# Multi-head attention with residual, then a top-k mixture-of-experts feed-forward layer

A Trainium2 kernel in raw Bass, and a series of changes to it. Each change is traced through the code, then its result is given.

The attention part loops over 8 batches of 64 units each: eight steps (four quads of heads by two query halves) of eight key chunks. In a unit the tensor engine writes four score tiles into the three-bank ring `st_bank`, the scalar engine puts their exponentials into `probs`, and `pv` accumulates into `o_bank`. Score tiles for the row maxima of the step two ahead pass through the ring `sm_bank` and are reduced by the vector engine, while projections, transposes and output products take turns in `job_bank` at the units that `JOBS` names. The SP queue moves data between buffers, and the Pool engine normalises, divides and adds the residual. The expert part starts inside the last batch and allocates its PSUM banks anew as `y_bank`, `g_bank` and `u_bank`; explicit semaphore counts order everything between engines.

## The inputs

The reference program's inputs, by name, type and shape:

~~~text
L0_attn_query: float32 [8, 1024, 256]
L0_attn_mask: int32 [2, 512]
L0_attn_q_w: float32 [256, 256]
L0_attn_q_b: float32 [256]
L0_attn_k_w: float32 [256, 256]
L0_attn_k_b: float32 [256]
L0_attn_v_w: float32 [256, 256]
L0_attn_v_b: float32 [256]
L0_attn_out_w: float32 [256, 256]
L0_attn_out_b: float32 [256]
L0_ffn_gate_w: float32 [16, 256]
L0_ffn_w_gate: float32 [16, 256, 128]
L0_ffn_w_up: float32 [16, 256, 128]
L0_ffn_w_down: float32 [16, 128, 256]
L0_ffn_sw_gate: float32 [256, 128]
L0_ffn_sw_up: float32 [256, 128]
L0_ffn_sw_down: float32 [128, 256]
~~~

## The kernel

This version passes the check below. Parts that the changes do not touch are left out, as marked.

~~~python
import concourse.bass as bass
from concourse import mybir
from contextlib import ExitStack
BATCHES, SEQ, D = 8, 1024, 256
HEADS = 16
DH = D // HEADS
CH = 128
CHUNKS = SEQ // CH
HALF = SEQ // 2
HC = HALF // CH
KD = D // 128
QUADS = HEADS // 4
STEPS = 2 * QUADS
UNITS = STEPS * CHUNKS
RING = 3
VW = 2 * DH
EXPERTS, HID, TOPK = 16, 128, 8
ALL_E = EXPERTS + 1
TOKENS = BATCHES * SEQ
GROUP = 512
GROUPS = TOKENS // GROUP
EPS = 1e-5
RSQRT_SEED = 0x5F3759DF
RECIP_SEED = 0x7EF311C7
# ... lines 25 to 27 left out
ALU = mybir.AluOpType
ACT = mybir.ActivationFunctionType
AX_X = mybir.AxisListType.X
PARTS = [(0, 0), (1, 0), (0, 1)]
JOBS = {
# ... lines 33 to 42 left out
X_STATS = {0: 0, 2: 1, 5: 2, 6: 3, 7: 4, 8: 5, 9: 6, 10: 7}
A_STATS = {14: (0, 0), 15: (0, 1), 17: (0, 2), 20: (0, 3), 30: (1, 0), 32: (1, 1), 36: (1, 2), 38: (1, 3)}
SPLITS = {39: (0, 0, 0), 46: (0, 1, 0), 3: (-1, 0, 1), 11: (-1, 1, 1)}
RECIPS = {27: (0, 0, 0), 35: (0, 1, 0), 59: (0, 0, 1), 4: (-1, 1, 1)}
SEEDS = {16: "x", 21: "a0", 40: "a1"}
FIRST_JOBS = [("XT", i) for i in range(4)] + [("QK", i) for i in range(8)]
PER_BATCH = {"XT": 4, "QK": 8, "V": 4, "SH": 8, "OP": 4}
def skipped(job, first, last):
    kind, off, i, part = job
    return off == -1 and first or off == 1 and last or last and kind == "SH" and i == STEPS
# ... lines 53 to 55 left out
def both_stages(nc, x, x1, wq, wk, wv, wo, biases, ob, ident_dram, out, comb_dram, gate_w, w_gate, w_up, w_down,
# ... lines 57 to 60 left out
    GC = GROUP // CH
    WC = 3 * D
    ctx = ExitStack()
    with ctx:
        def sb(name, shape, dt=F32):
            return ctx.enter_context(nc.sbuf_tensor(name, shape, dt))
        def sem(name):
            return ctx.enter_context(nc.semaphore(name))
        ident = sb("ident", [128, 128])
        def region():
            return nc.sbuf_base
# ... lines 72 to 123 left out
        with ExitStack() as banks:
            def pb(name, shape):
                return banks.enter_context(nc.psum_tensor(name, shape, F32))
# ... lines 127 to 130 left out
        with ExitStack() as banks:
            y_bank = banks.enter_context(nc.psum_tensor("y_bank", [128, GC, D], F32))
            u_last = banks.enter_context(nc.psum_tensor("u_bank1", [128, GROUP], F32))
            g_bank = [banks.enter_context(nc.psum_tensor(f"g_bank{i}", [128, GROUP], F32)) for i in range(2)]
            u_bank = [banks.enter_context(nc.psum_tensor("u_bank0", [128, GROUP], F32)), u_last]
        first_bank = [job_bank, o_bank]
        passed = {e: sem(f"passed_{e}") for e in ("dve", "pool", "sp")}
        const_loaded = sem("const_loaded")
        stacks_set = sem("stacks_set")
        bias_set = sem("bias_set")
        weights_split = sem("weights_split")
        x_loaded = sem("x_loaded")
        x_normed = sem("x_normed")
# ... lines 144 to 153 left out
        x1_stored = sem("x1_stored")
        stack_loaded = [sem(f"stack_loaded{q}") for q in range(QUADS)]
        v_copied = sem("v_copied")
        st_ready = sem("st_ready")
        exp_done = sem("exp_done")
        pv_done = sem("pv_done")
        smax_ready = sem("smax_ready")
        smax_read = sem("smax_read")
        row_max_ready = sem("row_max_ready")
        gathered = sem("gathered")
        recip_begun = sem("recip_begun")
        recip_chain = sem("recip_chain")
        two_set = sem("two_set")
# ... lines 167 to 177 left out
        def seed_no(chain, B):
            return seed_order.index((chain, B))
        def nth(kind, B, i):
            return B * PER_BATCH[kind] + (i + 1)
        GATHER_INC = 16 * 2 * 4
        def split_no(B, f, k):
            return 4 * B + 2 * k + f
        STACK_INC = 16 * (4 * 3 + 2)
        def over(place, used, name, shape, dt=F32):
            return nc.alloc_sbuf_tensor_at(name, shape, dt, offset=place + used)
        W_BYTES = 4 * ALL_E * WC
# ... lines 189 to 199 left out
        K = 1024
# ... lines 201 to 227 left out
        E = {n: sem(n) for n in names}
# ... lines 229 to 231 left out
        LN = GC + 12
        ROUTE = 1 + 2 * GC + 4
        LAST = BATCHES - 1
        EARLY = 12
        def lg4(part):
            return job_bank[:, 0:GC * 2 * EXPERTS].rearrange("p (c w e) -> p c w e", c=GC, w=2)[:, :, part, :]
        block = ctx.enter_context(nc.Block())
        @block.sync
        def _(sp):
# ... lines 241 to 250 left out
            def load_stack(B, q, first):
                m = q // 2
                sp.wait_ge(job_read["QK"], nth("QK", B, 4 * m + 3))
                if not first:
                    sp.wait_ge(st_ready, 4 * (UNITS * (B - 1) + 16 * (q + 1)))
                for j in range(4):
                    h, p, base = 4 * q + j, j // 2, 64 * (j % 2)
                    src = slice(DH * (h % 8), DH * (h % 8) + DH)
                    for rows, pair in ((0, slice(0, 4, 2)), (16, slice(1, 3)), (48, slice(0, 4, 3))):
                        sp.dma_start(qk_stack[q][base + rows:base + rows + DH, p, :, :].bitcast(F32),
                                     projected(B, m)[src, pair, :].bitcast(F32)).then_inc(stack_loaded[q], 16)
                for base in (0, 64):
                    sp.dma_start(qk_stack[q][base + 32:base + 33, :, 0, :].bitcast(F32),
                                 qk_stack[q][base + 33:base + 34, :, 0, :].bitcast(F32)).then_inc(stack_loaded[q], 16)
            def load_shift(B, s):
                q, f = (s // 2) % QUADS, s % 2
                sp.wait_ge(job_read["SH"], nth("SH", B, s))
                for j in range(4):
                    row = 64 * (j % 2) + 32
                    sp.dma_start(q_stack[q][j // 2][row:row + 1, f * HALF:(f + 1) * HALF].bitcast(F32),
                                 shift_row[f][HC * j:HC * (j + 1), :].bitcast(F32)).then_inc(shift_loaded, 16)
            def gather(B, s):
                q, f = s // 2, s % 2
                if q % 2 == 0 and B + q > 0:
                    sp.wait_ge(ctx_split, split_no(B, f, 0) + 1 if q else split_no(B - 1, f, 1) + 1)
                sp.wait_ge(o_stored, STEPS * B + s + 1)
                for j in range(4):
                    to = 64 * (q % 2) + DH * j
                    sp.dma_start(o_part[f][to:to + DH, :], o_sb[32 * j:32 * j + DH, :]).then_inc(gathered, 16)
                    sp.dma_start(sum_part[f][to:to + DH, :], o_sb[32 * j + DH:32 * j + 2 * DH, :]).then_inc(gathered, 16)
            def load_residual(B, f):
                wait_apart(sp, x1_stored, 16 * (2 * B + f + 1), passed["sp"])
                sp.dma_start(x_res[:, :, :], xv[:, bass.ds(B * CHUNKS + f * HC, HC), :]).then_inc(res_loaded, 16)
            def store_x1(B, f):
                wait_apart(sp, x1_ready, 2 * B + f + 2, passed["sp"])
                sp.dma_start(x1v[:, bass.ds(B * CHUNKS + f * HC, HC), :], x_res[:, :, :]).then_inc(x1_stored, 16)
            sp.sem_inc(x1_stored, 16)
            for q in range(QUADS):
# ... lines 289 to 293 left out
            def load_w(e):
                if e in (0, 6, 12):
                    sp.wait_ge(st_ready, 4 * (UNITS * LAST + 16 * (e // 6 + 1)))
                    sp.wait_ge(pv_done, UNITS * LAST + 16)
                if e < EXPERTS:
                    parts = (w_gate[e], w_up[e], w_down[e])
# ... lines 300 to 306 left out
                sp.dma_start(r[:, 2 * D:3 * D], parts[2]).then_inc(w_loaded[e], 16)
            def f_load_x(g):
                sp.wait_ge(x1_stored, 16 * (g + 2))
                if g == 0:
                    sp.wait_ge(v_copied, QUADS * BATCHES)
                sp.dma_start(fx_in[:, :, :], x1v[:, bass.ds(g * GC, GC), :]).then_inc(E["f_x_loaded"], 16)
            def store_comb(g):
                wait_apart(sp, E["cbT_read"], g + 1, f_passed["sp"])
                sp.dma_start(comb_dram[:, bass.ds(g * GROUP, GROUP)], combT[:, :]).then_inc(E["comb_stored"], 16)
            def load_cb(g, e):
                if e == 0:
                    wait_apart(sp, E["comb_stored"], 16 * (g + 1), f_passed["sp"])
                    if g == 0:
                        sp.wait_ge(st_ready, 4 * UNITS * BATCHES)
                n = EXPERTS * g + e
                if not (isinstance(n, int) and n < 4):
# ... lines 323 to 325 left out
            def load_res(g):
                wait_apart(sp, E["out_stored"], 16 * (g + 1), f_passed["sp"])
                if g == 0:
                    sp.wait_ge(ctx_split, 4 * BATCHES)
                sp.dma_start(fx_res[:, :, :], x1v[:, bass.ds(g * GC, GC), :]).then_inc(E["f_res_loaded"], 16)
            def store_out(g):
                wait_apart(sp, E["out_ready"], g + 2, f_passed["sp"])
                sp.dma_start(outv[:, bass.ds(g * GC, GC), :], fx_res[:, :, :]).then_inc(E["out_stored"], 16)
            sp.sem_inc(E["out_stored"], 16)
            def batch(b, first, last, next_last):
                if not first:
                    gather(b - 1, 7)
                    load_residual(b - 1, 0)
                load_shift(b, 1)
                if not first:
                    load_stack(b, 2, False)
                    load_stack(b, 3, False)
                for s in range(3):
                    gather(b, s)
                    load_shift(b, s + 2)
                    if last and s == 1:
                        f_load_x(0)
                        sp.dma_start(gate_raw[:, :], gate_w).then_inc(E["f_const_loaded"], 16)
                        for e in range(6):
                            load_w(e)
                if not first:
                    store_x1(b - 1, 0)
                    load_residual(b - 1, 1)
                if not (last or next_last):
# ... lines 355 to 412 left out
            store_out(GROUPS - 1)
            sp.wait_ge(E["out_stored"], 16 * (GROUPS + 1))
        @block.tensor
        def _(pe):
            mm = nc.tensor.matmul
            before = []
            def st(U, s, kc, j, new_step):
                q, f, p, e, tile = s // 2, s % 2, j // 2, j % 2, 4 * U + j
                if new_step is not None:
                    pe.wait_ge(shift_loaded, 64 * (new_step + 1))
                if tile >= RING:
                    pe.wait_ge(exp_done, tile - RING + 1)
                rows = slice(64 * e, 64 * e + 64)
                mm(st_bank[tile % RING][:, :], k_stack[q][p][rows, kc * CH:(kc + 1) * CH],
                   q_stack[q][p][rows, f * HALF:(f + 1) * HALF], start=True, stop=True).then_inc(st_ready, 1)
            def smax(S, s, kc, half, e):
                q, f = s // 2, s % 2
                p, c = kc // HC, kc % HC
                tok = f * HALF + c * CH
                n = 32 * S + 4 * kc + 2 * half + e
                if n >= RING:
                    pe.wait_ge(smax_read, n - RING + 1)
                rows = slice(64 * e, 64 * e + 64)
                mm(sm_bank[n % RING][:, :], q_stack[q][p][rows, tok:tok + CH],
                   k_stack[q][p][rows, half * HALF:(half + 1) * HALF], start=True, stop=True).then_inc(smax_ready, 1)
            def pv(U, S, s, kc):
                q = s // 2
                if kc == 0 and not (isinstance(S, int) and S == 0):
                    pe.wait_ge(o_stored, S)
                pe.wait_ge(exp_done, 4 * U + 4)
                for j in range(4):
                    last = mm(o_bank[32 * j:32 * j + 32, :], v_quad[q][:, kc, VW * j:VW * j + 32],
                              probs[0 if kc % 2 == 0 else 1][:, j, :], start=(kc == 0), stop=(kc == CHUNKS - 1))
                last.then_inc(pv_done, 1)
            def job(kind, B, i, part=None, job_bank=job_bank, banks=1, before=before):
                if part != 1:
                    if len(before) == banks:
                        pe.wait_ge(*before.pop(0))
                    before.append((job_read[kind], nth(kind, B, i)))
                parts = (0, 1) if part is None else (part,)
                if kind == "XT":
                    half, k = i // 2, i % 2
                    pe.wait_ge(x_normed, B * CHUNKS + HC * (half + 1))
                    for c in range(HC):
                        last = nc.tensor.transpose(job_bank[:, c * CH:(c + 1) * CH],
                                                   x_in[:, half * HC + c, k * 128:(k + 1) * 128], ident[:, :])
                elif kind == "QK":
                    m, half, n = i // 4, i // 2 % 2, "qk"[i % 2]
                    if part != 1:
                        pe.wait_ge(job_read["XT"], nth("XT", B, 2 * half + 1))
                    for k in parts:
                        for t, (a, w) in enumerate(PARTS):
                            last = mm(job_bank[:, :], w_parts[n][w][:, k, m * 128:(m + 1) * 128],
                                      xT[a][:, k, half * HALF:(half + 1) * HALF],
                                      start=(k == 0 and t == 0), stop=(k == KD - 1 and t == len(PARTS) - 1))
                elif kind == "V":
                    if part != 1:
                        pe.wait_ge(job_read["XT"], nth("XT", B, 3))
                    steps = [(k, a, w) for k in range(KD) for a, w in PARTS]
                    for c in [2 * i + n for n in parts]:
                        for t, (k, a, w) in enumerate(steps):
                            last = mm(job_bank[:, (c % 2) * D:(c % 2 + 1) * D], xT[a][:, k, c * CH:(c + 1) * CH],
                                      w_parts["v"][w][:, k, :], start=(t == 0), stop=(t == len(steps) - 1))
                elif kind == "SH":
                    pe.wait_ge(row_max_ready, nth("SH", B, i))
                    last = nc.tensor.transpose(job_bank[0:4 * HC, 0:CH], row_max[:, :], ident[:, :])
                else:
                    f, h = i // 2, i % 2
                    if part != 1:
                        pe.wait_ge(ctx_split, split_no(B, f, 1) + 1)
                    steps = [(k, a, w) for k in range(KD) for a, w in PARTS]
                    for c in [2 * h + n for n in parts]:
                        for t, (k, a, w) in enumerate(steps):
                            last = mm(job_bank[:, (c % 2) * D:(c % 2 + 1) * D], cT[f][a][:, k, c * CH:(c + 1) * CH],
                                      w_parts["o"][w][:, k, :], start=(t == 0), stop=(t == len(steps) - 1))
                if part != 0:
                    last.then_inc(job_ready[kind], 1)
            READ = {"XT": "xT_read", "LG": "lg_read", "CB": "cbT_read", "GT": "gT_read"}
            NTH = {"XT": KD, "LG": 1, "CB": 1, "GT": KD}
# ... lines 492 to 522 left out
            def gu(g, par, e, first):
                n = ALL_E * g + e
                if first and e < EARLY:
                    pe.wait_ge(E["w_split"], e + 1)
                elif first:
                    pe.wait_ge(E["w_split_late"], e - EARLY + 1)
                if n == 0:
                    pe.wait_ge(smax_read, 4 * UNITS * BATCHES)
                if n == 1:
                    pe.wait_ge(exp_done, 4 * UNITS * BATCHES)
                if e == 0:
                    pe.wait_ge(E["xT_read"], KD * (g + 1))
                if not (isinstance(n, int) and n < 2):
                    pe.wait_ge(E["gated_done"], n - 1)
                i = (e + par) % 2
                steps = [(k, a, b) for k in range(KD) for a, b in PARTS]
                for bank, col in ((g_bank[i], 0), (u_bank[i], D)):
                    for t, (k, a, b) in enumerate(steps):
                        last = mm(bank[:, :], w_exp[b][:, e, col + k * HID:col + (k + 1) * HID], fxT[par][a][:, k, :],
                                  start=(t == 0), stop=(t == len(steps) - 1))
                last.then_inc(E["gu_ready"], 1)
# ... lines 544 to 561 left out
            for n, (kind, i) in enumerate(FIRST_JOBS):
                if (kind, i) == ("QK", 0):
                    pe.wait_ge(weights_split, 9)
                job(kind, 0, i, job_bank=first_bank[n % 2], banks=2)
            pe.wait_ge(job_read["QK"], nth("QK", 0, 7))
            before.clear()
            pe.wait_ge(stack_loaded[0], STACK_INC)
            for S in range(2):
                for n in range(4 * CHUNKS):
                    smax(S, S, n // 4, n // 2 % 2, n % 2)
                if S == 0:
                    job("SH", 0, 0)
            for i in range(4):
                job("V", 0, i, job_bank=first_bank[(i + 1) % 2], banks=2)
            before.pop(0)
            for j in range(RING):
                st(0, 0, 0, j, 0)
            def batch(b, first, last):
                for u in range(UNITS):
                    s, kc = u // CHUNKS, u % CHUNKS
                    U, S = UNITS * b + u, STEPS * b + s
                    maxima = s + 2 < STEPS or not last
                    if kc == 0 and s % 2 == 0:
                        if maxima:
                            B2 = b if s < 6 else b + 1
                            pe.wait_ge(stack_loaded[(s // 2 + 1) % QUADS], STACK_INC * (B2 + 1))
                        pe.wait_ge(v_copied, QUADS * b + s // 2 + 1)
                    def maximum(half, e):
                        if maxima:
                            smax(S + 2, (s + 2) % STEPS, kc, half, e)
                    def scores(j):
                        if u + 1 < UNITS:
                            st(U + 1, (u + 1) // CHUNKS, (u + 1) % CHUNKS, j, S + 1 if kc == CHUNKS - 1 else None)
                        elif not last:
                            st(U + 1, 0, 0, j, S + 1)
                    if u == 0 and first:
                        st(U, s, kc, 3, None)
                    scores(0)
                    scores(1)
                    maximum(0, 0)
                    if last and u == UNITS - 1:
                        gu(0, 0, 0, True)
                    pv(U, S, s, kc)
                    maximum(0, 1)
                    scores(2)
                    maximum(1, 0)
                    scores(3)
                    if u in JOBS and not skipped(JOBS[u], first, last):
                        kind, off, i, part = JOBS[u]
                        job(kind, b + off, i, part)
                    maximum(1, 1)
                    if last:
                        if u in (45, 47):
                            gate_transposed((u - 45) // 2)
                        if u in (50, 52):
                            xt(0, 0, (u - 50) // 2)
                        if u == 54:
# ... lines 619 to 643 left out
        def _(act):
            def job(kind, B, i, job_bank=job_bank):
                act.wait_ge(job_ready[kind], nth(kind, B, i))
                if kind == "XT":
                    half, k = i // 2, i % 2
                    if not (isinstance(B, int) and B == 0):
                        act.wait_ge(job_ready["V"], nth("V", B - 1, 3))
                    nc.scalar.activation(xT[0][:, k, half * HALF:(half + 1) * HALF], job_bank[:, :],
                                         ACT.Identity).then_inc(job_hi["XT"], 1)
                elif kind == "QK":
                    m, n = i // 4, i % 2
                    if B > 0 and i % 4 == 0:
                        for q in ((2, 3) if m == 0 else (0, 1)):
                            act.wait_ge(stack_loaded[q], STACK_INC * (B + m))
                    nc.scalar.activation(half_of(B, i, 0), job_bank[:, :],
                                         ACT.Identity, bias=bias[:, n, m:m + 1]).then_inc(job_hi["QK"], 1)
                elif kind == "V":
                    if i == 0 and not (isinstance(B, int) and B == 0):
                        act.wait_ge(v_copied, QUADS * B)
                    nc.scalar.activation(v_stage[:, 2 * i:2 * i + 2, :, :],
                                         job_bank[:, :].rearrange("p (c h d) -> p c h d", c=2, h=HEADS),
                                         ACT.Copy).then_inc(job_read["V"], 1)
                elif kind == "OP":
                    f, h = i // 2, i % 2
                    if h == 0 and B > 0:
                        act.wait_ge(x1_ready, 2 * B + f)
                    nc.scalar.activation(attn_out[f][:, 2 * h:2 * h + 2, :],
                                         job_bank[:, :].rearrange("p (c d) -> p c d", c=2),
                                         ACT.Copy).then_inc(job_read["OP"], 1)
            act.wait_ge(weights_split, 9)
            act.wait_ge(bias_set, 2)
# ... lines 675 to 678 left out
            def store_o(S):
                act.wait_ge(pv_done, CHUNKS * S)
                if S > 1:
                    act.wait_ge(gathered, GATHER_INC * (S - 1))
                nc.scalar.activation(o_sb[:, :], o_bank[:, :], ACT.Copy).then_inc(o_stored, 1)
            def split_hi(B, f, k):
                act.wait_ge(divided, split_no(B, f, k) + 1)
                if B > 0:
                    act.wait_ge(job_ready["OP"], nth("OP", B - 1, 2 * f + 1))
                nc.scalar.activation(cT[f][0][:, k, :], o_part[f][:, :], ACT.Identity,
                                     bias=bias[:, 2, k:k + 1]).then_inc(ctx_hi, 1)
            a_ = nc.scalar.activation
            def weight_hi(e):
                if e == 0:
                    for q in (2, 3):
                        act.wait_ge(stack_loaded[q], STACK_INC * BATCHES)
                act.wait_ge(w_loaded[e], 48)
                a_(w_exp[0][:, e, :], f_w_raw[:, e, :], ACT.Copy).then_inc(E["w_hi_ready"], 1)
            def xt_hi(g, par, k):
# ... lines 698 to 700 left out
                a_(fxT[par][0][:, k, :], job_bank[:, :], ACT.Identity).then_inc(E["xT_hi_ready"], 1)
            def squares(g, c):
                act.wait_ge(E["f_x_normed"], GC * (g + 1))
                if c == 0 and not (isinstance(g, int) and g == 0):
# ... lines 705 to 716 left out
            def tanh(g):
                act.wait_ge(E["lg_read"], g + 1)
                if not (isinstance(g, int) and g == 0):
                    act.wait_ge(E["route_chain"], ROUTE * g)
                a_(scores[:, :, :], logits[:, :, :], ACT.Tanh, scale=0.5).then_inc(E["tanh_ready"], 1)
            def silu(g, par, e):
                n = ALL_E * g + e
# ... lines 724 to 743 left out
            def gate_squares():
                act.wait_ge(E["f_const_loaded"], 16)
                a_(x_sq[0:EXPERTS, :], gate_raw[:, :], ACT.Square, accum_out=gate_n[:, 0:1]).then_inc(E["gate_sq_ready"], 1)
            def gT_hi(k):
                act.wait_ge(E["gT_ready"], k + 1)
                a_(gT[0][:, k, :], job_bank[:, 0:EXPERTS], ACT.Identity).then_inc(E["gT_hi"], 1)
            def batch(b, first, last):
                for u in range(UNITS):
                    s, kc = u // CHUNKS, u % CHUNKS
                    U, S = UNITS * b + u, STEPS * b + s
                    for j in range(4):
                        act.wait_ge(st_ready, 4 * U + j + 1)
                        if j == 0 and U == 0:
                            act.wait_ge(stack_loaded[2], STACK_INC)
                            act.wait_ge(stack_loaded[3], STACK_INC)
                        if j == 0 and U >= 2:
                            act.wait_ge(pv_done, U - 1)
                        nc.scalar.activation(probs[kc % 2][:, j, :], st_bank[(4 * U + j) % RING][:, :],
                                             ACT.Exp).then_inc(exp_done, 1)
                    if kc == 0 and not (first and s == 0):
                        store_o(S)
                    if u - 1 in JOBS and not skipped(JOBS[u - 1], first, last):
                        kind, off, i, part = JOBS[u - 1]
                        if kind in ("XT", "QK", "V", "OP") and part != 0:
                            job(kind, b + off, i)
                    if u in SPLITS and not (first and SPLITS[u][0]):
                        off, f, k = SPLITS[u]
                        split_hi(b + off, f, k)
                    if last:
                        if u in (21, 23, 25, 27, 29, 31):
                            weight_hi((u - 21) // 2)
                        if u in (37, 38, 40, 41, 42, 43):
                            weight_hi({37: 6, 38: 7, 40: 8, 41: 9, 42: 10, 43: 11}[u])
                        if u == 22:
                            gate_squares()
                        if u in (44, 45, 47, 48):
                            squares(0, {44: 0, 45: 1, 47: 2, 48: 3}[u])
                        if u in (46, 48):
                            gT_hi((u - 46) // 2)
                        if u in (51, 53):
                            xt_hi(0, 0, (u - 51) // 2)
                        if u == 55:
                            small_logits(0)
# ... lines 787 to 817 left out
        def _(dve):
            v = nc.vector
            def ln_x_stats(B, c):
                if c == 0:
                    dve.wait_ge(x_loaded, 16 * (B + 1))
                    if B > 0:
                        dve.wait_ge(x_normed, CHUNKS * B)
                v.bn_stats(stats[:, c, :], x_in[:, c, :]).then_inc(stats_x_done, 1)
            def ln_x_aggr(B, c):
                wait_apart(dve, stats_x_done, CHUNKS * B + c + 1, passed["dve"])
                v.bn_aggr(mv_x[:, c, :], stats[:, c, :]).then_inc(mean_x_ready, 1)
            def ln_a_stats(B, f, c):
                wait_apart(dve, op_biased, PER_BATCH["OP"] * B + 2 * f + c // 2 + 1, passed["dve"])
                if B > 0 and c == 0:
                    dve.wait_ge(x1_ready, 2 * B + f)
# ... lines 833 to 836 left out
            def seed(n, var, mv, dst):
                v.tensor_scalar(var, mv, EPS, None, ALU.add).then_inc(seed_chain, 1)
                dve.wait_ge(seed_chain, 3 * n + 1)
                v.tensor_scalar(dst.bitcast(I32), var.bitcast(I32), 1, None,
                                ALU.logical_shift_right).then_inc(seed_chain, 1)
                dve.wait_ge(seed_chain, 3 * n + 2)
                v.tensor_scalar(dst.bitcast(I32), dst.bitcast(I32), -1, RSQRT_SEED, ALU.mult,
                                ALU.add).then_inc(seed_chain, 1)
            def seed_x(B):
                dve.wait_ge(mean_x_ready, CHUNKS * (B + 1))
                seed(seed_no("x", B), var_x[:, :], mv_x[:, :, 1], rstd_x[:, :])
            def seed_a(B, f):
                dve.wait_ge(mean_a_ready, HC * (2 * B + f + 1))
                seed(seed_no(f"a{f}", B), var_a[f][:, :], mv_a[f][:, :, 1], rstd_a[f][:, :])
            def reduce(S, s, kc, half):
                f = s % 2
                p, c = kc // HC, kc % HC
                for e in range(2):
                    n = 32 * S + 4 * kc + 2 * half + e
                    dve.wait_ge(smax_ready, n + 1)
                    v.reduce_max(score_max[f][:, HC * (2 * p + e) + c, half:half + 1], sm_bank[n % RING][:, :],
                                 AX_X).then_inc(smax_read, 1)
            def combine_maxima(S, f):
                dve.wait_ge(smax_read, 32 * (S + 1))
                if not (isinstance(S, int) and S == 0):
                    dve.wait_ge(job_ready["SH"], S)
                v.tensor_tensor(row_max[:, :], score_max[f][:, :, 0], score_max[f][:, :, 1],
                                ALU.max).then_inc(row_max_ready, 1)
            def job(kind, B, i, job_bank=job_bank):
                if kind in ("XT", "QK"):
                    dve.wait_ge(job_hi[kind], nth(kind, B, i))
                    if kind == "XT":
                        half, k = i // 2, i % 2
                        at = (slice(None), k, slice(half * HALF, (half + 1) * HALF))
                        v.tensor_tensor(xT[1][at], job_bank[:, :], xT[0][at].bitcast(F32),
                                        ALU.subtract).then_inc(job_read[kind], 1)
                    else:
                        m, n = i // 4, i % 2
                        v.scalar_tensor_tensor(half_of(B, i, 1), job_bank[:, :], bias[:, n, m:m + 1],
                                               half_of(B, i, 0).bitcast(F32), ALU.add,
                                               ALU.subtract).then_inc(job_read[kind], 1)
                    return
                if kind in ("V", "OP"):
                    return
                dve.wait_ge(job_ready[kind], nth(kind, B, i))
                if kind == "SH":
                    f = i % 2
                    S = STEPS * B + i
                    if not (isinstance(S, int) and S < 2):
                        dve.wait_ge(shift_loaded, 64 * (S - 1))
                    v.tensor_scalar(shift_row[f][:, :], job_bank[0:4 * HC, 0:CH], -1.0, None,
                                    ALU.mult).then_inc(job_read["SH"], 1)
            def sum_recip(B, f, k):
                dve.wait_ge(gathered, GATHER_INC * (STEPS * B + 4 * k + 2 + f + 1))
                n = split_no(B, f, k)
                if n:
# ... lines 893 to 899 left out
            def weight_lo(e):
                dve.wait_ge(E["w_hi_ready"], e + 1)
                v.tensor_tensor(w_exp[1][:, e, :], f_w_raw[:, e, :], w_exp[0][:, e, :].bitcast(F32),
                                ALU.subtract).then_inc(E["w_split_late"], 1)
            def rsqrt_step(n, dst, var_, source, guard, tmp, chain, base):
# ... lines 905 to 918 left out
                ins.then_inc(chain, 1)
            def ln_stats(g, first_group, chunks):
                dve.wait_ge(E["f_x_loaded"], 16 * (g + 1))
                if not first_group:
                    dve.wait_ge(E["f_x_normed"], GC * g)
                for c in chunks:
                    v.bn_stats(f_stats[:, c, :], fx_in[:, c, :]).then_inc(E["ln_chain"], 1)
                for c in chunks:
                    wait_apart(dve, E["ln_chain"], LN * g + c + 1, f_passed["dve"])
                    v.bn_aggr(f_mv[:, c, :], f_stats[:, c, :]).then_inc(E["f_mean_ready"], 1)
            def ln_rstd(g, n):
                if n == 0:
                    dve.wait_ge(E["f_mean_ready"], GC * (g + 1))
                rsqrt_step(n, f_rstd[:, :], f_var[:, :], f_mv[:, :, 1], (EPS, ALU.add), f_newton[:, :],
                           E["ln_chain"], LN * g + GC)
# ... lines 934 to 1010 left out
            def y_rstd(g, n):
                if n == 0:
                    dve.wait_ge(E["y_mean_ready"], GC * (g + 1))
                rsqrt_step(n, rstd_y[:, :], var_y[:, :], mv_y[:, :, 1], (EPS, ALU.add), newton_y[:, :],
                           E["y_chain"], LN * g + GC)
            def gate_step(n):
                if n == 0:
                    dve.wait_ge(E["gate_sq_ready"], 1)
                if n < 12:
                    rsqrt_step(n, gate_n[:, 1:2], gate_n[:, 0:1], gate_n[:, 0:1], (1e-24, ALU.max), gate_n[:, 2:3],
                               E["gate_chain"], 0)
                else:
                    dve.wait_ge(E["gate_chain"], 12)
                    v.tensor_scalar(gate_raw[:, :], gate_raw[:, :], gate_n[:, 1:2], None, ALU.mult).then_inc(E["gate_ready"], 1)
            def gT_lo(k):
                dve.wait_ge(E["gT_hi"], k + 1)
                v.tensor_tensor(gT[1][:, k, :], job_bank[:, 0:EXPERTS], gT[0][:, k, :].bitcast(F32),
                                ALU.subtract).then_inc(E["gT_read"], 1)
            def group_0(u):
                if 24 <= u < 28:
                    ln_stats(0, True, (u - 24,))
                if 28 <= u < 32:
                    for n in range(3):
                        ln_rstd(0, 3 * (u - 28) + n)
                if 32 <= u < 36:
                    for n in range(3):
                        gate_step(3 * (u - 32) + n)
                if u == 36:
                    gate_step(12)
                if u in (47, 49):
                    gT_lo((u - 47) // 2)
                if u in (50, 51):
                    for n in range(6):
                        norm_step(0, 6 * (u - 50) + n)
                if u in (52, 54):
                    xt_lo(0, 0, (u - 52) // 2)
                if u == 56:
                    sum_logits(0)
                    scale_logits(0)
                if u == 57:
                    dve.wait_ge(st_ready, 4 * (UNITS * LAST + 48))
                    for n in range(6):
                        route_step(0, n)
# ... lines 1054 to 1063 left out
            dve.wait_ge(const_loaded, 16 * 8)
            v.tensor_scalar(scaled[:, :, :], w_raw["q"], DH ** -0.5, None, ALU.mult).then_inc(weights_split, 1)
            v.tensor_scalar(bias[:, 0, :], bias_raw[:, 0, :], DH ** -0.5, None, ALU.mult).then_inc(bias_set, 1)
            v.tensor_copy(bias[:, 1:3, :], bias_raw[:, 1:3, :]).then_inc(bias_set, 1)
            dve.wait_ge(bias_set, 2)
# ... lines 1069 to 1085 left out
            def batch(b, first, last):
                for u in range(UNITS):
                    s, kc = u // CHUNKS, u % CHUNKS
                    S = STEPS * b + s
                    maxima = s + 2 < STEPS or not last
                    if kc == 0 and not (last and s == STEPS - 1):
                        combine_maxima(S + 1, (s + 1) % 2)
                    if u - 1 in JOBS and not skipped(JOBS[u - 1], first, last):
                        kind, off, i, part = JOBS[u - 1]
                        if part != 0:
                            job(kind, b + off, i)
                    if maxima:
                        reduce(S + 2, (s + 2) % STEPS, kc, 0)
                    if u in SPLITS and not (first and SPLITS[u][0]):
                        off, f, k = SPLITS[u]
                        split_lo(b + off, f, k)
                    if u in RECIPS and not (first and RECIPS[u][0]):
                        off, f, k = RECIPS[u]
                        sum_recip(b + off, f, k)
# ... lines 1105 to 1177 left out
        def _(pool):
# ... lines 1179 to 1197 left out
            def norm_x(B):
                rsqrt(seed_no("x", B), rstd_x[:, :], var_x[:, :], newton[:, :])
                for c in range(CHUNKS):
                    g.tensor_scalar(x_in[:, c, :], x_in[:, c, :], mv_x[:, c, 0:1], rstd_x[:, c:c + 1],
                                    ALU.subtract, ALU.mult).then_inc(x_normed, 1)
            def add_bias(B, f):
                for h in range(2):
                    wait_apart(pool, job_read["OP"], nth("OP", B, 2 * f + h), passed["pool"])
                    at = attn_out[f][:, 2 * h:2 * h + 2, :]
                    g.tensor_tensor(at, at, out_bias[:, :, :], ALU.add).then_inc(op_biased, 1)
            def divide(B, f, k):
                n = split_no(B, f, k)
                wait_apart(pool, recip_begun, n + 1, passed["pool"])
                for i in range(3):
                    if i:
                        pool.wait_ge(recip_chain, 9 * n + 3 * i)
                    g.tensor_tensor(recip_tmp[:, :], sum_part[f][:, :], recip[:, :], ALU.mult).then_inc(recip_chain, 1)
                    pool.wait_ge(recip_chain, 9 * n + 3 * i + 1)
                    g.tensor_tensor(recip_tmp[:, :], two[:, :].to_broadcast([128, HALF]), recip_tmp[:, :],
                                    ALU.subtract).then_inc(recip_chain, 1)
                    pool.wait_ge(recip_chain, 9 * n + 3 * i + 2)
                    g.tensor_tensor(recip[:, :], recip[:, :], recip_tmp[:, :], ALU.mult).then_inc(recip_chain, 1)
                wait_apart(pool, recip_chain, 9 * (n + 1), passed["pool"])
                g.tensor_tensor(o_part[f][:, :], o_part[f][:, :], recip[:, :], ALU.mult).then_inc(divided, 1)
            def copy_v(B, q, first):
                wait_apart(pool, job_read["V"], nth("V", B, 3), passed["pool"])
                if not first:
                    wait_apart(pool, pv_done, UNITS * (B - 1) + 16 * (q + 1), passed["pool"])
                g.tensor_copy(v_quad[q][:, :, :].rearrange("p c (h w) -> p c h w", h=4)[:, :, :, 0:DH],
                              v_stage[:, :, 4 * q:4 * q + 4, :]).then_inc(v_copied, 1)
            def residual(B, f):
                H = 2 * B + f
                rsqrt(seed_no(f"a{f}", B), rstd_a[f][:, :], var_a[f][:, :], newton_a[f][:, :])
                for c in range(HC):
                    g.tensor_scalar(attn_out[f][:, c, :], attn_out[f][:, c, :], mv_a[f][:, c, 0:1], rstd_a[f][:, c:c + 1],
                                    ALU.subtract, ALU.mult).then_inc(pool_chain, 1)
                wait_apart(pool, res_loaded, 16 * (H + 1), passed["pool"])
                wait_apart(pool, pool_chain, HC * (H + 1), passed["pool"])
                g.tensor_tensor(x_res[:, :, :], attn_out[f][:, :, :], x_res[:, :, :], ALU.add).then_inc(x1_ready, 1)
            gp = nc.gpsimd
            def weight_lo(e):
                wait_apart(pool, E["w_hi_ready"], e + 1, f_passed["pool"])
                gp.tensor_tensor(w_exp[1][:, e, :], f_w_raw[:, e, :], w_exp[0][:, e, :].bitcast(F32),
                                 ALU.subtract).then_inc(E["w_split"], 1)
            def f_norm_x(g):
                wait_apart(pool, E["ln_chain"], LN * (g + 1), f_passed["pool"])
                for c in range(GC):
                    gp.tensor_scalar(fx_in[:, c, :], fx_in[:, c, :], f_mv[:, c, 0:1], f_rstd[:, c:c + 1],
                                     ALU.subtract, ALU.mult).then_inc(E["f_x_normed"], 1)
# ... lines 1247 to 1263 left out
                copy_v(0, q, True)
            def batch(b, first, last):
                copy_v(b, 3, first)
                if not first:
                    divide(b - 1, 1, 1)
                    add_bias(b - 1, 0)
                if not last:
                    norm_x(b + 1)
                if not first:
                    residual(b - 1, 0)
                    add_bias(b - 1, 1)
                if last:
                    for e in range(4):
                        weight_lo(e)
                divide(b, 0, 0)
                if last:
                    f_norm_x(0)
                    for e in range(4, 6):
                        weight_lo(e)
                divide(b, 1, 0)
                if not first:
                    residual(b - 1, 1)
                if last:
# ... lines 1287 to 1310 left out
ATTENTION = []
def attention_stage(nc, *arguments):
    ATTENTION[:] = arguments
def expert_stage(nc, x1, out, comb_dram, gate_w, w_gate, w_up, w_down, sw_gate, sw_up, sw_down, ident_dram):
    x, x1, wq, wk, wv, wo, biases, ob, ident_dram = ATTENTION
    both_stages(nc, x, x1, wq, wk, wv, wo, biases, ob, ident_dram, out, comb_dram, gate_w, w_gate, w_up, w_down,
                sw_gate, sw_up, sw_down)
def kernel(**inputs):
# ... lines 1319 to 1333 left out
    t = {n: nc.dram_tensor(f"in_{n}", v.shape, mybir.dt.from_np(v.dtype), kind="ExternalInput").ap() for n, v in laid.items()}
    out = nc.dram_tensor("out", (TOKENS, D), F32, kind="ExternalOutput").ap()
    x1 = nc.dram_tensor("x1", (TOKENS, D), F32).ap()
    comb_dram = nc.dram_tensor("comb_dram", (EXPERTS, TOKENS), F32).ap()
# ... lines 1338 to 1343 left out
~~~

## The check

Each version is built for the chip and then run in the instruction-level simulator with its race detector on. The run must end, and the outputs must be finite and agree with the reference within bounds. A version can fail by a data race (a PSUM bank conflict among them), a semaphore race, a deadlock, NaN or inf, wrong values, a read of memory that it has not written, or a refusal by the build. The simulator fills memory that was never written with NaN and refuses most reads of bytes that still belong to an earlier tile.

## Change 1, to the kernel above

This one passes the check and is taken as given; some later changes start from it.

~~~diff
--- before.py
+++ after.py
@@ -134,6 +134,10 @@
             g_bank = [banks.enter_context(nc.psum_tensor(f"g_bank{i}", [128, GROUP], F32)) for i in range(2)]
             u_bank = [banks.enter_context(nc.psum_tensor("u_bank0", [128, GROUP], F32)), u_last]
         first_bank = [job_bank, o_bank]
+        LATE = 4 * (UNITS * (BATCHES - 1) + 51)
+        late_bank = [st_bank[(LATE + i) % RING] for i in range(RING)] + [sm_bank[i] for i in (1, 0, 2)]
+        def bank_of(tile):
+            return st_bank[tile % RING] if tile < LATE else late_bank[(tile - LATE) % 6]
         passed = {e: sem(f"passed_{e}") for e in ("dve", "pool", "sp")}
         const_loaded = sem("const_loaded")
         stacks_set = sem("stacks_set")
@@ -337,6 +341,9 @@
                     gather(b - 1, 7)
                     load_residual(b - 1, 0)
                 load_shift(b, 1)
+                if last:
+                    f_load_x(0)
+                    sp.dma_start(gate_raw[:, :], gate_w).then_inc(E["f_const_loaded"], 16)
                 if not first:
                     load_stack(b, 2, False)
                     load_stack(b, 3, False)
@@ -344,8 +351,6 @@
                     gather(b, s)
                     load_shift(b, s + 2)
                     if last and s == 1:
-                        f_load_x(0)
-                        sp.dma_start(gate_raw[:, :], gate_w).then_inc(E["f_const_loaded"], 16)
                         for e in range(6):
                             load_w(e)
                 if not first:
@@ -420,10 +425,14 @@
                 q, f, p, e, tile = s // 2, s % 2, j // 2, j % 2, 4 * U + j
                 if new_step is not None:
                     pe.wait_ge(shift_loaded, 64 * (new_step + 1))
-                if tile >= RING:
+                if tile >= LATE + 6:
+                    pe.wait_ge(exp_done, tile - 6 + 1)
+                elif tile >= LATE + RING:
+                    pe.wait_ge(smax_read, 4 * UNITS * BATCHES)
+                elif tile >= RING:
                     pe.wait_ge(exp_done, tile - RING + 1)
                 rows = slice(64 * e, 64 * e + 64)
-                mm(st_bank[tile % RING][:, :], k_stack[q][p][rows, kc * CH:(kc + 1) * CH],
+                mm(bank_of(tile)[:, :], k_stack[q][p][rows, kc * CH:(kc + 1) * CH],
                    q_stack[q][p][rows, f * HALF:(f + 1) * HALF], start=True, stop=True).then_inc(st_ready, 1)
             def smax(S, s, kc, half, e):
                 q, f = s // 2, s % 2
@@ -527,7 +536,7 @@
                 elif first:
                     pe.wait_ge(E["w_split_late"], e - EARLY + 1)
                 if n == 0:
-                    pe.wait_ge(smax_read, 4 * UNITS * BATCHES)
+                    pe.wait_ge(exp_done, 4 * UNITS * BATCHES - 4)
                 if n == 1:
                     pe.wait_ge(exp_done, 4 * UNITS * BATCHES)
                 if e == 0:
@@ -596,16 +605,22 @@
                             st(U + 1, 0, 0, j, S + 1)
                     if u == 0 and first:
                         st(U, s, kc, 3, None)
+                    late = last and u >= 50
                     scores(0)
                     scores(1)
+                    if late:
+                        scores(2)
+                        scores(3)
                     maximum(0, 0)
                     if last and u == UNITS - 1:
                         gu(0, 0, 0, True)
                     pv(U, S, s, kc)
                     maximum(0, 1)
-                    scores(2)
+                    if not late:
+                        scores(2)
                     maximum(1, 0)
-                    scores(3)
+                    if not late:
+                        scores(3)
                     if u in JOBS and not skipped(JOBS[u], first, last):
                         kind, off, i, part = JOBS[u]
                         job(kind, b + off, i, part)
@@ -758,7 +773,7 @@
                             act.wait_ge(stack_loaded[3], STACK_INC)
                         if j == 0 and U >= 2:
                             act.wait_ge(pv_done, U - 1)
-                        nc.scalar.activation(probs[kc % 2][:, j, :], st_bank[(4 * U + j) % RING][:, :],
+                        nc.scalar.activation(probs[kc % 2][:, j, :], bank_of(4 * U + j)[:, :],
                                              ACT.Exp).then_inc(exp_done, 1)
                     if kc == 0 and not (first and s == 0):
                         store_o(S)
@@ -774,10 +789,10 @@
                             weight_hi((u - 21) // 2)
                         if u in (37, 38, 40, 41, 42, 43):
                             weight_hi({37: 6, 38: 7, 40: 8, 41: 9, 42: 10, 43: 11}[u])
-                        if u == 22:
+                        if u == 8:
                             gate_squares()
-                        if u in (44, 45, 47, 48):
-                            squares(0, {44: 0, 45: 1, 47: 2, 48: 3}[u])
+                        if u in (32, 33, 34, 35):
+                            squares(0, u - 32)
                         if u in (46, 48):
                             gT_hi((u - 46) // 2)
                         if u in (51, 53):
@@ -1027,15 +1042,15 @@
                 v.tensor_tensor(gT[1][:, k, :], job_bank[:, 0:EXPERTS], gT[0][:, k, :].bitcast(F32),
                                 ALU.subtract).then_inc(E["gT_read"], 1)
             def group_0(u):
-                if 24 <= u < 28:
-                    ln_stats(0, True, (u - 24,))
-                if 28 <= u < 32:
-                    for n in range(3):
-                        ln_rstd(0, 3 * (u - 28) + n)
-                if 32 <= u < 36:
-                    for n in range(3):
-                        gate_step(3 * (u - 32) + n)
-                if u == 36:
+                if 5 <= u < 9:
+                    ln_stats(0, True, (u - 5,))
+                if 9 <= u < 15:
+                    for n in range(2):
+                        ln_rstd(0, 2 * (u - 9) + n)
+                if 15 <= u < 21:
+                    for n in range(2):
+                        gate_step(2 * (u - 15) + n)
+                if u == 22:
                     gate_step(12)
                 if u in (47, 49):
                     gT_lo((u - 47) // 2)
@@ -1267,7 +1282,9 @@
                 if not first:
                     divide(b - 1, 1, 1)
                     add_bias(b - 1, 0)
-                if not last:
+                if last:
+                    f_norm_x(0)
+                else:
                     norm_x(b + 1)
                 if not first:
                     residual(b - 1, 0)
@@ -1277,7 +1294,6 @@
                         weight_lo(e)
                 divide(b, 0, 0)
                 if last:
-                    f_norm_x(0)
                     for e in range(4, 6):
                         weight_lo(e)
                 divide(b, 1, 0)
~~~

## Change 2, on top of change 1

~~~diff
--- before.py
+++ after.py
@@ -616,11 +616,9 @@
                         gu(0, 0, 0, True)
                     pv(U, S, s, kc)
                     maximum(0, 1)
-                    if not late:
-                        scores(2)
+                    scores(2)
                     maximum(1, 0)
-                    if not late:
-                        scores(3)
+                    scores(3)
                     if u in JOBS and not skipped(JOBS[u], first, last):
                         kind, off, i, part = JOBS[u]
                         job(kind, b + off, i, part)
@@ -773,7 +771,7 @@
                             act.wait_ge(stack_loaded[3], STACK_INC)
                         if j == 0 and U >= 2:
                             act.wait_ge(pv_done, U - 1)
-                        nc.scalar.activation(probs[kc % 2][:, j, :], bank_of(4 * U + j)[:, :],
+                        nc.scalar.activation(probs[kc % 2][:, j, :], st_bank[(4 * U + j) % RING][:, :],
                                              ACT.Exp).then_inc(exp_done, 1)
                     if kc == 0 and not (first and s == 0):
                         store_o(S)
~~~

This issues `scores(2)` and `scores(3)` after `pv` in every unit, keeps the early pair for late units, and makes the exponential read `st_bank` by `RING`. Two things are to be checked: whether each score tile is written once, so that `st_ready` counts one per tile, and whether the exponential reads the bank that `st` chose through `bank_of` for every tile.

With `late = last and u >= 50`, unit 50 of the last batch runs `scores(2)` and `scores(3)` under `if late:` and then again, unguarded, after `pv`. `LATE` is 4 * (64 * 7 + 51) = 1996, so tiles `LATE + 2` and `LATE + 3` are each written twice, and every write carries `.then_inc(st_ready, 1)`.

Tile `LATE + 2` lies in `st_bank[0]`, since 1998 % 3 is 0. Its first write brings `st_ready` to the `4 * U + j + 1` that its exponential waits for. Its second write waits only for `exp_done` at `tile - RING + 1`, which is `LATE` and covers tiles up to `LATE - 1`; the `pv` in between asks for the same count. Nothing orders that write against the exponential reading `st_bank[0]`, and the Trainium skill's PSUM page calls two engines on one bank and quadrant at once a collision.

At the second place, tile `LATE + 3` goes to `sm_bank[1]` through `bank_of`, while the exponential reads `st_bank[1]`. That is the following exponential, so the doubled write is met first.

Verdict: it fails with a data race.

Result: the version failed with a data race.

~~~text
PsumBankConflict: PSUM bank conflict (core 0): Activation READ(st_bank0) and the earlier PE WRITE(st_bank0) both use PSUM bank 0, partitions 0-31, and nothing orders them: the earlier instruction is PE instruction #7343 and engine Activation is only synchronized with PE instructions through #7337. Two engines may not access one 2048-byte PSUM bank within the same 32-partition quadrant at the same time, reads included and whether or not their bytes overlap (here partitions 0-127 on PE and 0-127 on Activation): the bank is one single-ported RAM per partition and the hardware does not arbitrate. On trn2 the NEFF runs to completion and NRT reports TRAINIUM_NC_ERROR_TYPE_PSUM_COLLISION (NRT_EXEC_COMPLETED_WITH_ERR, code 1004), a colliding read can return corrupted data and a colliding Activation or DVE write is mostly dropped; measured for every pairing of a PE write, an Activation read or write and a DVE read or write in one block, clean across quadrants and across banks. Order the two with a semaphore wait, or put them on different banks. (neuron-cc's scheduler fences such pairs, in a pass concourse does not run; Tile serializes the accesses to each PSUM bank.)
[cut]
~~~

## Change 3, to the kernel above

~~~diff
--- before.py
+++ after.py
@@ -527,7 +527,7 @@
                 elif first:
                     pe.wait_ge(E["w_split_late"], e - EARLY + 1)
                 if n == 0:
-                    pe.wait_ge(smax_read, 4 * UNITS * BATCHES)
+                    pe.wait_ge(exp_done, 4 * UNITS * BATCHES - 4)
                 if n == 1:
                     pe.wait_ge(exp_done, 4 * UNITS * BATCHES)
                 if e == 0:
~~~

This makes the first `gu` wait for all but the last four `exp_done` increments instead of for every `smax_read` increment. Two things are to be checked: whether the last `reduce` reads of the banks that `g_bank[0]` and `u_bank[0]` occupy are still ordered before the first `gu` writes them, and whether `exp_done` can reach the new count without work the tensor engine issues after that wait.

`gu(0, 0, 0, True)` is issued in unit 63 of the last batch. There `maxima` is false from `s` = 6 on, so the last `smax` goes out in unit 47. The dropped count, 4 * 64 * 8 = 2048, is 64 steps of 32 reduces. `combine_maxima` for step 63 waits for `smax_read` at `32 * (S + 1)`, also 2048, before it adds to `row_max_ready`. The SH job of step 63 waits for 64 of those, its `load_shift` waits for `job_read["SH"]` at 64, and in unit 55 `st` with `new_step` 63 waits for `shift_loaded` at 64 * 64 = 4096. The tensor engine is thus ordered behind every reduce eight units before `gu`.

The new count is 2048 - 4 = 2044. In unit 62, `pv` with `U` = 510 waits for `exp_done` at 4 * 510 + 4 = 2044, ahead of `gu` on the same queue. The score tiles behind those exponentials, of units up to 510, were all issued by unit 61. The count needs nothing issued after the wait.

Verdict: it passes the check.

Result: the version passed the check.

## Change 4, on top of change 1

~~~diff
--- before.py
+++ after.py
@@ -14,6 +14,8 @@
 UNITS = STEPS * CHUNKS
 RING = 3
 VW = 2 * DH
+HEAD_AT = (0, 2, 1, 3)
+MAX_AT = ((0, 1), (1, 1), (0, 0), (1, 0))
 EXPERTS, HID, TOPK = 16, 128, 8
 ALL_E = EXPERTS + 1
 TOKENS = BATCHES * SEQ
@@ -161,6 +163,7 @@
         st_ready = sem("st_ready")
         exp_done = sem("exp_done")
         pv_done = sem("pv_done")
+        pv_half_done = sem("pv_half_done")
         smax_ready = sem("smax_ready")
         smax_read = sem("smax_read")
         row_max_ready = sem("row_max_ready")
@@ -421,10 +424,15 @@
         def _(pe):
             mm = nc.tensor.matmul
             before = []
-            def st(U, s, kc, j, new_step):
-                q, f, p, e, tile = s // 2, s % 2, j // 2, j % 2, 4 * U + j
-                if new_step is not None:
-                    pe.wait_ge(shift_loaded, 64 * (new_step + 1))
+            def st(tile):
+                U, i = tile // 4, tile % 4
+                if U >= UNITS * BATCHES:
+                    return
+                S, kc, j = U // CHUNKS, U % CHUNKS, HEAD_AT[i]
+                s = S % STEPS
+                q, f, p, e = s // 2, s % 2, j // 2, j % 2
+                if kc == 0 and i == 0:
+                    pe.wait_ge(shift_loaded, 64 * (S + 1))
                 if tile >= LATE + 6:
                     pe.wait_ge(exp_done, tile - 6 + 1)
                 elif tile >= LATE + RING:
@@ -434,11 +442,12 @@
                 rows = slice(64 * e, 64 * e + 64)
                 mm(bank_of(tile)[:, :], k_stack[q][p][rows, kc * CH:(kc + 1) * CH],
                    q_stack[q][p][rows, f * HALF:(f + 1) * HALF], start=True, stop=True).then_inc(st_ready, 1)
-            def smax(S, s, kc, half, e):
+            def smax(S, s, kc, i):
                 q, f = s // 2, s % 2
                 p, c = kc // HC, kc % HC
+                half, e = MAX_AT[i]
                 tok = f * HALF + c * CH
-                n = 32 * S + 4 * kc + 2 * half + e
+                n = 32 * S + 4 * kc + i
                 if n >= RING:
                     pe.wait_ge(smax_read, n - RING + 1)
                 rows = slice(64 * e, 64 * e + 64)
@@ -536,7 +545,7 @@
                 elif first:
                     pe.wait_ge(E["w_split_late"], e - EARLY + 1)
                 if n == 0:
-                    pe.wait_ge(exp_done, 4 * UNITS * BATCHES - 4)
+                    pe.wait_ge(smax_read, 4 * UNITS * BATCHES)
                 if n == 1:
                     pe.wait_ge(exp_done, 4 * UNITS * BATCHES)
                 if e == 0:
@@ -577,14 +586,14 @@
             pe.wait_ge(stack_loaded[0], STACK_INC)
             for S in range(2):
                 for n in range(4 * CHUNKS):
-                    smax(S, S, n // 4, n // 2 % 2, n % 2)
+                    smax(S, S, n // 4, n % 4)
                 if S == 0:
                     job("SH", 0, 0)
             for i in range(4):
                 job("V", 0, i, job_bank=first_bank[(i + 1) % 2], banks=2)
             before.pop(0)
-            for j in range(RING):
-                st(0, 0, 0, j, 0)
+            for tile in range(6):
+                st(tile)
             def batch(b, first, last):
                 for u in range(UNITS):
                     s, kc = u // CHUNKS, u % CHUNKS
@@ -595,36 +604,25 @@
                             B2 = b if s < 6 else b + 1
                             pe.wait_ge(stack_loaded[(s // 2 + 1) % QUADS], STACK_INC * (B2 + 1))
                         pe.wait_ge(v_copied, QUADS * b + s // 2 + 1)
-                    def maximum(half, e):
+                    def maximum(i):
                         if maxima:
-                            smax(S + 2, (s + 2) % STEPS, kc, half, e)
-                    def scores(j):
-                        if u + 1 < UNITS:
-                            st(U + 1, (u + 1) // CHUNKS, (u + 1) % CHUNKS, j, S + 1 if kc == CHUNKS - 1 else None)
-                        elif not last:
-                            st(U + 1, 0, 0, j, S + 1)
-                    if u == 0 and first:
-                        st(U, s, kc, 3, None)
-                    late = last and u >= 50
-                    scores(0)
-                    scores(1)
-                    if late:
-                        scores(2)
-                        scores(3)
-                    maximum(0, 0)
+                            smax(S + 2, (s + 2) % STEPS, kc, i)
                     if last and u == UNITS - 1:
                         gu(0, 0, 0, True)
-                    pv(U, S, s, kc)
-                    maximum(0, 1)
-                    if not late:
-                        scores(2)
-                    maximum(1, 0)
-                    if not late:
-                        scores(3)
+                    pe.wait_ge(exp_done, 4 * U + 4)
+                    st(4 * U + 6)
+                    pv(S, s, kc, 0)
+                    maximum(0)
+                    st(4 * U + 7)
+                    maximum(1)
+                    st(4 * U + 8)
+                    maximum(2)
+                    pv(S, s, kc, 1)
+                    st(4 * U + 9)
                     if u in JOBS and not skipped(JOBS[u], first, last):
                         kind, off, i, part = JOBS[u]
                         job(kind, b + off, i, part)
-                    maximum(1, 1)
+                    maximum(3)
                     if last:
                         if u in (45, 47):
                             gate_transposed((u - 45) // 2)
@@ -773,7 +771,7 @@
                             act.wait_ge(stack_loaded[3], STACK_INC)
                         if j == 0 and U >= 2:
                             act.wait_ge(pv_done, U - 1)
-                        nc.scalar.activation(probs[kc % 2][:, j, :], bank_of(4 * U + j)[:, :],
+                        nc.scalar.activation(probs[kc % 2][:, HEAD_AT[j], :], bank_of(4 * U + j)[:, :],
                                              ACT.Exp).then_inc(exp_done, 1)
                     if kc == 0 and not (first and s == 0):
                         store_o(S)
@@ -863,11 +861,12 @@
             def seed_a(B, f):
                 dve.wait_ge(mean_a_ready, HC * (2 * B + f + 1))
                 seed(seed_no(f"a{f}", B), var_a[f][:, :], mv_a[f][:, :, 1], rstd_a[f][:, :])
-            def reduce(S, s, kc, half):
+            def reduce(S, s, kc, pair):
                 f = s % 2
                 p, c = kc // HC, kc % HC
-                for e in range(2):
-                    n = 32 * S + 4 * kc + 2 * half + e
+                for i in (2 * pair, 2 * pair + 1):
+                    half, e = MAX_AT[i]
+                    n = 32 * S + 4 * kc + i
                     dve.wait_ge(smax_ready, n + 1)
                     v.reduce_max(score_max[f][:, HC * (2 * p + e) + c, half:half + 1], sm_bank[n % RING][:, :],
                                  AX_X).then_inc(smax_read, 1)
~~~

This indexes score tiles by one running number, reorders heads and maxima by `HEAD_AT` and `MAX_AT`, calls `pv` in two parts and returns the first `gu` to `smax_read`. Two things are to be checked: whether the definition of `pv` takes the arguments the new calls pass and increments `pv_done` as its waiters count, and whether `st` and the exponential agree on each tile's bank and head.

The definition is still `def pv(U, S, s, kc):`, and the new calls are `pv(S, s, kc, 0)` and `pv(S, s, kc, 1)`. Four arguments bind, but shifted: the step lands in `U`, the chunk in `s`, and the part in `kc`. In the first unit the second call has `U` = 0 and `kc` = 1, so it waits for `exp_done` at 4 and reads `probs[1]`, which the exponentials of tiles 4 to 7 fill.

Before that call the strongest wait is that of `st(4 * U + 8)`: `exp_done` at 8 - 3 + 1 = 6, so tiles 0 to 5 are done. Head 0 of `probs[1]` comes from tile 4 and is safe. By `HEAD_AT`, head 1 comes from tile 6, and no wait covers it, so the matmul for `j` = 1 reads `probs[1]` unordered against the scalar engine's write.

At the second place both sides use `bank_of` and `HEAD_AT` alike. `pv_done` also rises twice per unit, but the exponentials wait on it only from `U >= 2`, after tile 6, so the read comes first.

Verdict: it fails with a data race.

Result: the version failed with a data race.

~~~text
RaceCondition: Single-core race (core 0)
READ(probs) without proper synchronization with prior op WRITE(probs) which is Activation instruction #23, but this READ is only synchronized with Activation instructions through #22.
Prior Instruction I-26688 : ACT Activation wait:S[st_ready]>=7 out=[dt.float32@probs_set+2560:[[4096, 128], [1, 512]]] in=[dt.float32@st_bank0_set:[[512, 128], [1, 512]], 0, 1, 0] func=ActivationFunctionType.Exp  update:S[exp_done]++1
Current Instruction I-3053 :  PE Matmult out=[dt.float32@o_bank_set+16384:[[512, 32], [1, 512]]] in=[dt.float32@probs_set+2560:[[4096, 128], [1, 512]], dt.float32@v_quad0_set+160:[[1024, 128], [1, 32]]] start_tensor_calc=False stop_tensor_calc=False tile_size=(128, 32) tile_position=(0, 32) 
~~~

## Change 5, on top of change 1

~~~diff
--- before.py
+++ after.py
@@ -536,7 +536,7 @@
                 elif first:
                     pe.wait_ge(E["w_split_late"], e - EARLY + 1)
                 if n == 0:
-                    pe.wait_ge(exp_done, 4 * UNITS * BATCHES - 4)
+                    pe.wait_ge(smax_read, 4 * UNITS * BATCHES)
                 if n == 1:
                     pe.wait_ge(exp_done, 4 * UNITS * BATCHES)
                 if e == 0:
~~~

This makes the first `gu` wait for all `smax_read` increments instead of all but the last four `exp_done` increments. Two things are to be checked: whether exponentials of late score tiles that `bank_of` placed in `sm_bank` are ordered before `gu` writes `g_bank[0]` and `u_bank[0]`, and whether `smax_read` reaches its full count without work issued after that wait.

`LATE` is 1996, and `late_bank` puts tiles with `(tile - LATE) % 6` of 3, 4 and 5 into `sm_bank[1]`, `sm_bank[0]` and `sm_bank[2]`. Tiles 2042 and 2043 are the last in `sm_bank[0]` and `sm_bank[2]`. The dropped line asked for `exp_done` at 4 * 64 * 8 - 4 = 2044, the exponentials of tiles 0 to 2043. In unit 62 `pv` with `U` = 510 waits for `exp_done` at 4 * 510 + 4 = 2044, and it precedes `gu` of unit 63 on the tensor queue. The dropped wait therefore added no order: the same tiles stay covered, and the same four, 2044 to 2047, stay open to the first `gu`.

The new count is 2048, the reduces of 64 steps at 32 each. In the last batch `maxima` is false from `s` = 6, so unit 47 issues the last `smax`. In unit 50 `scores(3)` writes tile 1999, which is `LATE + RING`, and there `st` already waits for `smax_read` at `4 * UNITS * BATCHES`. The count stands before `gu` is reached.

Verdict: it passes the check.

Result: the version passed the check.
